# A change to a kernel

A Trainium2 kernel in raw Bass. Each change is traced through the code before it is run; then its result is given, and at the end why.

## The inputs

From the reference program:

~~~python
kernel_name = 'mk_recurrent_d1_jaxref_r8_073b31'
_drawn_inputs = setup_inputs
def setup_inputs(seed: int=0):
    np.random.seed(seed)
    _w = jnp.asarray
    def _L0_attn_setup():
        import jax, jax.numpy as jnp
        import numpy as np
        D_MODEL = 256
        NHEAD = 16
        LN_EPS = 1e-05
        key = jax.random.key(seed)
        ks = jax.random.split(key, 6)
        scale = 1.0 / np.sqrt(D_MODEL)
        return {'x': jax.random.normal(ks[0], (4, 512, D_MODEL), dtype=jnp.float32), 'Wq': jax.random.normal(ks[1], (D_MODEL, D_MODEL), dtype=jnp.float32) * scale, 'Wv': jax.random.normal(ks[2], (D_MODEL, D_MODEL), dtype=jnp.float32) * scale, 'Wg': jax.random.normal(ks[3], (D_MODEL, D_MODEL), dtype=jnp.float32) * scale, 'Wo': jax.random.normal(ks[4], (D_MODEL, D_MODEL), dtype=jnp.float32) * scale, 'beta': jnp.full((NHEAD,), -0.2, dtype=jnp.float32), 'ln_g': jnp.ones((D_MODEL,), dtype=jnp.float32), 'ln_b': jnp.zeros((D_MODEL,), dtype=jnp.float32)}
    _L0_attn_in = _L0_attn_setup()
    def _L0_ffn_setup():
        import jax, jax.numpy as jnp
        import numpy as np
        NUM_EXPERTS = 8
        TOP_K = 2
        key = jax.random.key(seed)
        ks = jax.random.split(key, 5)
        B, L, D, H = (2, 256, 256, 512)
        return {'layer_input': jax.random.normal(ks[0], (B, L, D), jnp.float32), 'router_weight': jax.random.normal(ks[1], (NUM_EXPERTS, D), jnp.float32) * 0.02, 'w_in': jax.random.normal(ks[2], (NUM_EXPERTS, 2 * H, D), jnp.float32) * 0.02, 'w_out': jax.random.normal(ks[3], (NUM_EXPERTS, D, H), jnp.float32) * 0.02, 'bias': jax.random.normal(ks[4], (D,), jnp.float32) * 0.02}
    _L0_ffn_in = _L0_ffn_setup()
    _d = {'L0_attn_x': _L0_attn_in['x'], 'L0_attn_Wq': _L0_attn_in['Wq'], 'L0_attn_Wv': _L0_attn_in['Wv'], 'L0_attn_Wg': _L0_attn_in['Wg'], 'L0_attn_Wo': _L0_attn_in['Wo'], 'L0_attn_beta': _L0_attn_in['beta'], 'L0_attn_ln_g': _L0_attn_in['ln_g'], 'L0_attn_ln_b': _L0_attn_in['ln_b'], 'L0_ffn_router_weight': _L0_ffn_in['router_weight'], 'L0_ffn_w_in': _L0_ffn_in['w_in'], 'L0_ffn_w_out': _L0_ffn_in['w_out'], 'L0_ffn_bias': _L0_ffn_in['bias']}
    _x0 = _d['L0_attn_x']
    _d['L0_attn_x'] = jax.random.normal(jax.random.fold_in(jax.random.key(seed), 1), (8, 512, 256), dtype=_x0.dtype)
    del _x0
    return _d
def setup_inputs(seed=0):
    import zlib
    import numpy as np
    out = dict(_drawn_inputs(seed))
    spreads = {'L0_attn_beta': (-0.20000000298023224, 0.6),
     'L0_attn_ln_g': (1.0, 0.6),
     'L0_attn_ln_b': (0.0, 0.8)}
    factors = {'L0_attn_Wq': 6.976,
     'L0_attn_Wv': 6.883,
     'L0_attn_Wg': 7.312,
     'L0_attn_Wo': 6.877,
     'L0_ffn_router_weight': 8.0,
     'L0_ffn_w_in': 8.0,
     'L0_ffn_w_out': 8.0,
     'L0_ffn_bias': 37.82}
    for name, (base, spread) in spreads.items():
        noise = np.random.default_rng([zlib.crc32(name.encode()), seed]).standard_normal(out[name].shape)
        drawn = base * np.exp(spread * noise) if base else spread * noise
        out[name] = jnp.asarray(drawn.astype(out[name].dtype))
    for name, factor in factors.items():
        out[name] = (out[name] * factor).astype(out[name].dtype)
    return out
~~~

## The kernel

This version passes the check below. Parts that the changes do not touch are left out, as marked.

~~~python
from contextlib import ExitStack
import numpy as np
import concourse.bass as bass
from concourse import mybir
F32, F16, I32 = mybir.dt.float32, mybir.dt.float16, mybir.dt.int32
ALU, ACT, AX = mybir.AluOpType, mybir.ActivationFunctionType, mybir.AxisListType
P = 128
B, S, D = 8, 512, 256
T = B * S
NT = T // P
KD = D // P
TPC = S // P
CH = B
NH = 16
E, HID, TOPK = 8, 512, 2
# ... lines 16 to 22 left out
ROW = D + META
EW = KD * 2 * HID + KH * D
EARLY = 6
CONVERT = 6
PIECES = 4
# ... lines 28 to 33 stand in the diff
WSCALE = 16.0
EPS = 1e-5
MASKED = -3.0e38
# ... lines 37 to 43 stand in the diff
    with eng.Fori(peeled, end - stride + 1, stride) as i:
        body(i)
def build(nc, x, wq, wv, wg, wo, beta, ln_g, ln_b, router, w_exp, bias, out):
    ctx = ExitStack()
    with ctx:
        def sb(name, shape, dt=F32):
            return ctx.enter_context(nc.sbuf_tensor(name, shape, dt))
# ... lines 51 to 54 left out
        w_raw = sb("w_raw", [P, E * EW])
        w_hi = w_raw[:, 0:E * EW // 2].bitcast(F16)
        w_lo = w_raw[:, E * EW // 2:E * EW].bitcast(F16)
        xst = w_raw[:, E * EW - NT * D:E * EW].rearrange("p (t d) -> p t d", d=D)
        rows_raw = sb("rows_raw", [P, NT * ROW])
        rows = rows_raw[:, :].rearrange("p (t r) -> p t r", r=ROW)
        xs_raw = sb("xs_raw", [P, NT * D])
        xnT = xs_raw[:, :].bitcast(F16).rearrange("p (c q n) -> p c q n", c=CH, q=2 * KD)
        s_all = xs_raw[:, :].rearrange("p (t d) -> p t d", d=D)
        WORK = 5 * KD * S + X_EARLY * TPC * D
        work = sb("work", [P, WORK])
# ... lines 66 to 75 left out
        x_early = work[:, at[0]:WORK].rearrange("p (t d) -> p t d", d=D)
# ... lines 77 to 95 left out
        y_in = [part(w_raw, TPC * TOPK * D).rearrange("p (t c d) -> p t c d", t=TPC, c=TOPK)
                for _ in range(CH)]
        x_late = part(w_raw, (CH - X_EARLY) * TPC * D).rearrange("p (t d) -> p t d", d=D)
        assert at[0] <= E * EW
        res = [a[:, :, 0, :] for a in y_in]
# ... lines 101 to 105 left out
        by_tile, by_expert = ((NT, E), "te"), ((GROUPS, E, GT), "get")
        e_of, lg_lo, lg, lg2, cand = [routing(*by_tile) for _ in range(5)]
        oh = [routing(*by_tile) for _ in range(TOPK)]
        run, slot_of = [routing(*by_expert) for _ in range(2)]
        seg = routing((E, GT), "et")
# ... lines 111 to 118 left out
        before = routing((P,), "k", dt=F16, words=P // 2)
# ... lines 120 to 123 left out
        wat_hi = sb("wat_hi", [P, 4, KD, D], F16)
        wat_lo = sb("wat_lo", [P, 4, KD, D], F16)
        rt_st = sb("rt_st", [P, KD, E])
        rt = sb("rt", [P, KD, 2, E], F16)
        ident32 = sb("ident32", [P, P])
        fill32 = sb("fill32", [P, ROW])
# ... lines 130 to 138 stand in the diff
        blk_row = sb("blk_row", [1, BLOCKS], I32)
        pos_i = [sb(f"pos_i{c}", [P, NT], I32) for c in range(TOPK)]
        bankA, bankB, bankC, bankD = [
            ctx.enter_context(nc.psum_tensor(f"bank{n}", [P, 2, 512], F32)) for n in "ABCD"]
        AB = [bankA, bankB]
# ... lines 144 to 147 left out
        x_loaded = [sem(f"x_loaded{i}") for i in range(2)]
# ... lines 149 to 151 left out
        consts, pool_step = sem("consts"), sem("pool_step")
# ... lines 153 to 155 left out
        bn_done, x_var, x_rstd, x_norm = map(sem, ("bn_done", "x_var", "x_rstd", "x_norm"))
        xt_ps, xt_hi_ready, xt_lo_ready = map(sem, ("xt_ps", "xt_hi_ready", "xt_lo_ready"))
        logits_done, lg_lo_ready, route_step, chosen_ready, ranks_done = map(
            sem, ("logits_done", "lg_lo_ready", "route_step", "chosen_ready", "ranks_done"))
# ... lines 160 to 168 left out
        w_hi_ready, w_lo_ready = sem("w_hi_ready"), sem("w_lo_ready")
        x_early_loaded, x_late_loaded = sem("x_early_loaded"), sem("x_late_loaded")
# ... lines 171 to 176 left out
        y_loaded = [sem(f"y_loaded{c}") for c in range(CH)]
        moe_sum, moe_silu, gated, res_ready, late_ready = map(
            sem, ("moe_sum", "moe_silu", "gated", "res_ready", "late_ready"))
        stored = sem("stored")
        x_v = x.rearrange("(t p) d -> p t d", p=P)
# ... lines 182 to 187 left out
        def _(sp):
            def load_x(g):
                for i in range(2):
                    if not isinstance(g, int) or g >= 2:
                        sp.wait_ge(x_loaded[i], g * 8)
                    sp.dma_start(xst[:, bass.ds(g * TPC + i * TPC, TPC), :],
                                 x_v[:, bass.ds(g * TPC + i * TPC, TPC), :]).then_inc(x_loaded[i], 16)
            repeat(sp, 2, CH, 2, load_x)
            def load_w(c):
                for i in range(PIECES):
                    if not isinstance(c, int) or i >= STAGES:
# ... lines 199 to 205 stand in the diff
            for e in range(E):
# ... lines 207 to 214 stand in the diff
                if not isinstance(b, int) or b >= 2:
                    sp.wait_ge(slot_t_ps, b - 1)
                    sp.wait_ge(meta_ready, b - 1)
                row = sp.value_load(blk_row[0:1, bass.ds(b, 1)], min_val=0, max_val=E * REGION // P)
                sp.dma_start(slot_in[i], slots_v[:, bass.ds(row, SB), :]).then_inc(slot_loaded[i], 16)
# ... lines 220 to 222 left out
            repeat(sp, 2, BLOCKS - 1, 2, two)
            load_slots(BLOCKS - 1, (BLOCKS - 1) % 2)
            sp.wait_ge(y_scattered[0], 16 * SB * ((BLOCKS + 1) // 2))
            sp.wait_ge(y_scattered[1], 16 * SB * (BLOCKS // 2))
            for c in range(CH):
                sp.dma_start(y_in[c], y_v[:, c * TPC:(c + 1) * TPC, :, :]).then_inc(y_loaded[c], 16)
# ... lines 229 to 238 stand in the diff
        def _(pool):
            n = [0]
            def step(ins):
                n[0] += 1
# ... lines 243 to 246 left out
            pool.nop().then_inc(consts, 1)
            pool.memset(neg_half[:, :], -0.5)
            pool.memset(spare[:, :], 0.0)
# ... lines 250 to 256 left out
            pool.nop().then_inc(consts, 1)
            def rstd(i, var_ready, count, out_ready):
                pool.wait_ge(var_ready, count)
                pool.tensor_scalar(stat[i][:, 2, :], mv[i][:, :, 0], -1.0, None, ALU.mult)
                step(pool.tensor_scalar(stat[i][:, 0, :], mv[i][:, :, 1], EPS, None, ALU.add))
# ... lines 262 to 269 stand in the diff
                      allow_small_or_imprecise_dtypes=True)
            pool.iota(blk_of[:, :], [[1, BLOCKS]], base=0, channel_multiplier=0,
                      allow_small_or_imprecise_dtypes=True)
            pool.iota(region[:, :], [[REGION, E]], base=0, channel_multiplier=0,
                      allow_small_or_imprecise_dtypes=True)
# ... lines 275 to 283 stand in the diff
                    bounds_check=SLOTS - 1, oob_is_err=False).then_inc(rows_scattered, 16)
            scatters = [(pos_i[k][:, t:t + 1], rows[:, t, :]) for t in range(NT) for k in range(TOPK)]
            def scatter(first, end):
                for a in range(first, end):
                    slot, row = scatters[a]
                    if a % (TOPK * GT) == 0:
                        pool.wait_ge(routed, a // (TOPK * GT) + 1)
                    pool.indirect_dma_start(
                        out=slots_dram, out_offset=bass.IndirectOffsetOnAxis(slot, 0), in_=row, in_offset=None,
                        bounds_check=SLOTS - 1, oob_is_err=False).then_inc(rows_scattered, 16)
            done = SCATTERS_FIRST
            scatter(0, done)
            for c in range(EARLY):
# ... lines 297 to 303 stand in the diff
            def meta(b, i, first):
                pool.wait_ge(slot_loaded[i], b * 8 + 16 if i == 0 else b * 8 + 8)
                if not first:
                    pool.wait_ge(y_sb, b - 1)
                    pool.wait_ge(y_scattered[i], b * 16 if i == 0 else b * 16 - 16)
                e_b = blk_e[:, bass.ds(b, 1)].to_broadcast([P, SB])
# ... lines 310 to 312 left out
                pool.tensor_tensor(spare[:, i:i + 1], spare[:, 6:7], spare[:, 6:7], ALU.add)
# ... lines 314 to 320 left out
                pool.tensor_tensor(gate_c[i][:, :], gate_c[i][:, :], slot_in[i][:, :, D + 2], ALU.add)
                pool.tensor_copy(dest[i][:, :], dest_f[i][:, :]).then_inc(meta_ready, 1)
            def scatter_y(b, i):
                pool.wait_ge(y_sb, b + 1)
                pool.wait_ge(meta_ready, b + 1)
                pool.tensor_tensor(spare[:, 2 + i:3 + i], spare[:, 6:7], spare[:, 6:7], ALU.add)
                for s in range(SB):
                    pool.indirect_dma_start(
                        out=y_dram, out_offset=bass.IndirectOffsetOnAxis(dest[i][:, s:s + 1], 0),
                        in_=ys[i][:, s, :], in_offset=None,
                        bounds_check=ROWS_OUT - 1, oob_is_err=False).then_inc(y_scattered[i], 16)
            pool.wait_ge(rows_scattered, 16 * N_SCATTERS)
# ... lines 333 to 335 left out
            with pool.Fori(2, BLOCKS - 2, 2) as b:
# ... lines 337 to 339 left out
                scatter_y(b, 0)
            meta(BLOCKS - 1, 0, False)
            scatter_y(BLOCKS - 2, 1)
            scatter_y(BLOCKS - 1, 0)
# ... lines 344 to 358 stand in the diff
            act.dma_start(rt_st[:, :, :], router).then_inc(rt_loaded, 16)
            for n, a in enumerate((wq, wv, wg, wo)):
                act.dma_start(wat_st[:, n, :, :], a.rearrange("(k p) d -> p k d", p=P))\
# ... lines 362 to 374 stand in the diff
                                          bias=stat[i][:, 2, j % TPC:j % TPC + 1],
                                          scale=stat[i][:, 1, j % TPC:j % TPC + 1])
                last.then_inc(x_norm, 1)
            def high_xt(g, i):
                act.wait_ge(xt_ps, g + 1)
                act.activation(xnT[:, g, 0:KD, :], AB[i][:, :, :], ACT.Copy).then_inc(xt_hi_ready, 1)
            def route(g):
                tiles = slice(g * GT, (g + 1) * GT)
                act.wait_ge(logits_done, (g + 1) * GC)
                act.activation(lg_lo[:, tiles, :], logits_ps[:, tiles, 1, :], ACT.Copy).then_inc(lg_lo_ready, 1)
            def route_gates(g):
# ... lines 386 to 394 stand in the diff
                if g == GC + 2:
                    route_gates(0)
            high_xt(CH - 1, 1)
            route(1)
            route_gates(1)
            def affine(c):
                act.wait_ge(zt_ps, c)
                if not isinstance(c, int) or c >= 2:
# ... lines 403 to 406 left out
            def split_p(c):
                if not isinstance(c, int) or c >= 2:
# ... lines 409 to 412 left out
            def convert_w(c, i):
                act.wait_ge(wst_loaded[i % STAGES], c * (PIECES // STAGES * 16) + (i // STAGES * 16 + 16))
                act.activation(w_hi[:, bass.ds((c * PIECES + i) * PIECE, PIECE)], wst[:, i % STAGES, :],
                               ACT.Copy, scale=WSCALE).then_inc(w_hi_ready, 1)
            def keep_s(c):
                act.wait_ge(o_ps, c)
# ... lines 419 to 425 stand in the diff
                    split_p(c)
                act.wait_ge(g_ps, c + 1)
                if later:
                    act.wait_ge(p_ready, KD * c)
# ... lines 430 to 435 stand in the diff
                for j in range(TPC):
                    last = act.activation(z[:, j, :], bankD[:, j // 2, j % 2 * D:j % 2 * D + D],
                                          ACT.Identity, bias=stat[0][:, 2, j:j + 1],
                                          scale=stat[0][:, 1, j:j + 1])
                last.then_inc(z_ready, 1)
                if later:
                    keep_s(c)
            repeat(act, 1, CONVERT, 1, recur)
            for c in range(CONVERT, EARLY):
                recur(c, convert=False)
# ... lines 446 to 450 left out
            def halves(b, i, first, last=False):
                for j in range(2):
# ... lines 453 to 457 left out
                    act.activation(sil[j], AB[j][:, :, 0:BLOCK], ACT.Silu,
                                   scale=1.0 / WSCALE).then_inc(sil_ready, 1)
                    act.wait_ge(g_ready, b * 2 + j + 1)
                    if first < 0:
                        act.wait_ge(y_ps, b - 1)
                    act.activation(g_hi[i][:, 2 * j:2 * j + 2, :], g32[j], ACT.Copy)\
# ... lines 464 to 469 stand in the diff
            act.activation(half_bias, half_bias, ACT.Copy, scale=0.5).then_inc(bias_halved, 1)
            halves(1, 1, 0)
            with act.Fori(2, BLOCKS - 2, 2) as b:
# ... lines 473 to 489 stand in the diff
        def _(dve):
            n = [0]
            def step(ins):
                n[0] += 1
                ins.then_inc(route_step, 1)
                dve.wait_ge(route_step, n[0])
            dve.wait_ge(rt_hi, 1)
            dve.scalar_tensor_tensor(rt[:, :, 1, :], rt_st[:, :, :], WSCALE, rt[:, :, 0, :],
                                     ALU.mult, ALU.subtract).then_inc(rt_split, 1)
# ... lines 499 to 517 stand in the diff
            def low_xt(g, i):
                dve.wait_ge(xt_hi_ready, g + 1)
# ... lines 520 to 527 stand in the diff
            def choose(g):
                tiles = slice(g * GT, (g + 1) * GT)
                def by_token(a):
                    return a[:, tiles].unsqueeze(2).to_broadcast([P, GT, E])
                lg_g, lg2_g, cand_g, e_g = lg[:, tiles, :], lg2[:, tiles, :], cand[:, tiles, :], e_of[:, tiles, :]
                dve.wait_ge(lg_lo_ready, g + 1)
                dve.wait_ge(consts, 3)
                step(dve.tensor_tensor(lg_g, logits_ps[:, tiles, 0, :], lg_lo[:, tiles, :], ALU.add))
                for c, src in enumerate((lg_g, lg2_g)):
                    step(dve.tensor_reduce(top[c][:, tiles], src, AX.X, ALU.max))
                    step(dve.tensor_tensor(cand_g, src, by_token(top[c]), ALU.is_equal))
                    step(dve.scalar_tensor_tensor(cand_g, cand_g, -16.0, e_g, ALU.mult, ALU.add))
                    step(dve.tensor_reduce(least[c][:, tiles], cand_g, AX.X, ALU.min))
                    step(dve.tensor_tensor(oh[c][:, tiles, :], cand_g, by_token(least[c]), ALU.is_equal))
                    if c == 0:
                        step(dve.scalar_tensor_tensor(lg2_g, oh[0][:, tiles, :], MASKED, lg_g,
                                                      ALU.mult, ALU.add))
                dve.tensor_tensor(chosen[:, g, :, :].rearrange("p e t -> p t e"), oh[0][:, tiles, :],
                                  oh[1][:, tiles, :], ALU.add).then_inc(chosen_ready, 1)
                dve.tensor_tensor(th[:, tiles], top[0][:, tiles], top[1][:, tiles], ALU.subtract)\
                   .then_inc(tops_ready, 1)
            def place(g):
                tiles = slice(g * GT, (g + 1) * GT)
                run_g, slot_g, cand_g = run[:, g, :, :], slot_of[:, g, :, :], cand[:, tiles, :]
                flat = "p e t -> p (e t)"
                dve.wait_ge(ranks_done, g + 1)
                step(dve.tensor_tensor_scan(run_g.rearrange(flat), seg[:, :, :].rearrange(flat),
                                            total_ps[:, g, :, :].rearrange(flat), 0.0, ALU.mult, ALU.add))
                step(dve.tensor_tensor(slot_g, run_g, total_ps[:, g, :, :], ALU.subtract))
                step(dve.tensor_tensor(slot_g, slot_g, rank_ps[:, g, :, :], ALU.add))
                start = region if g == 0 else base
                step(dve.tensor_tensor(slot_g, slot_g, start[:, :].unsqueeze(2).to_broadcast([P, E, GT]),
                                       ALU.add))
                for c in range(TOPK):
                    step(dve.tensor_tensor(cand_g, oh[c][:, tiles, :], slot_g.rearrange("p e t -> p t e"),
                                           ALU.mult))
                    step(dve.tensor_reduce(pos[c][:, tiles], cand_g, AX.X, ALU.add))
                    dve.tensor_copy(pos_i[c][:, tiles], pos[c][:, tiles])
                dve.tensor_copy(rows[:, tiles, D], least[0][:, tiles])
                dve.tensor_copy(rows[:, tiles, D + 3], tok_row[:, tiles])
                dve.wait_ge(th_ready, g + 1)
                dve.tensor_scalar(rows[:, tiles, D + 1], th[:, tiles], 1.0 / WSCALE, None, ALU.mult)
                dve.tensor_scalar(rows[:, tiles, D + 2], th[:, tiles], -0.5 / WSCALE, 0.5 / WSCALE,
                                  ALU.mult, ALU.add).then_inc(routed, 1)
# ... lines 572 to 586 stand in the diff
                step(dve.tensor_single_scalar(n_blk_i[:, :], n_blk_i[:, :], BLOCK.bit_length() - 1,
                                              ALU.logical_shift_right))
                step(dve.tensor_copy(n_blk[:, :], n_blk_i[:, :]))
                step(dve.tensor_tensor_scan(blk_end[:, :], seg[:, 0, 1:E + 1], n_blk[:, :], 0.0,
                                            ALU.mult, ALU.add))
                by_block = [P, BLOCKS, E]
                step(dve.tensor_tensor(blk_le[:, :, :], blk_end[:, :].unsqueeze(1).to_broadcast(by_block),
                                       blk_of[:, :].unsqueeze(2).to_broadcast(by_block), ALU.is_le))
                dve.tensor_tensor(blk_n[:, :, :], blk_le[:, :, :], n_blk[:, :].unsqueeze(1).to_broadcast(by_block),
                                  ALU.mult)
                step(dve.tensor_reduce(blk_e8[:, :], blk_le[:, :, :], AX.X, ALU.add))
                step(dve.tensor_reduce(blk_s[:, :], blk_n[:, :, :], AX.X, ALU.add))
                step(dve.tensor_tensor(blk_row_f[:, :], blk_of[:, :], blk_s[:, :], ALU.subtract))
                step(dve.scalar_tensor_tensor(blk_row_f[:, :], blk_e8[:, :], float(REGION // BLOCK), blk_row_f[:, :],
                                              ALU.mult, ALU.add))
                dve.tensor_scalar(blk_row[:, :], blk_row_f[0:1, :], float(SB), float(E * REGION // P), ALU.mult, ALU.min)
                step(dve.tensor_single_scalar(blk_e8[:, :], blk_e8[:, :], float(E - 1), ALU.min))
                dve.tensor_single_scalar(blk_off[:, :], blk_e8[0:1, :], float(EW), ALU.mult)
                dve.tensor_single_scalar(blk_e[:, :], blk_e8[:, :], -16.0, ALU.add)
                dve.tensor_tensor(pad_row[:, :], region[0:1, :], n_e[0:1, :], ALU.add).then_inc(blocks_ready, 1)
            dve.wait_ge(lam_ready, 1)
            def recur(c, convert=True):
                later = not isinstance(c, int) or c >= 1
                dve.wait_ge(v_ps, c + 1)
                if later:
                    dve.wait_ge(yt_ps, c)
                for m in range(KD):
                    last = dve.tensor_tensor_scan(states[:, m, :], cols[:, 3, m:m + 1].to_broadcast([P, S]),
                                                  bankA[:, m, :], 0.0, ALU.mult, ALU.add)
                last.then_inc(states_ready, 1)
                dve.wait_ge(q_ps, c + 1)
                dve.wait_ge(states_ready, c + 1)
                dve.scalar_tensor_tensor(states, bankB[:, :, :], 1.0 / WSCALE ** 2, states, ALU.mult, ALU.mult)\
                   .then_inc(prod_ready, 1)
# ... lines 621 to 627 stand in the diff
                else:
                    dve.wait_ge(x_var, CH)
                for j in range(TPC):
                    last = dve.bn_stats(bn[0][:, j, :], bankD[:, j // 2, j % 2 * D:j % 2 * D + D])
                last.then_inc(ybn_done, 1)
                dve.wait_ge(ybn_done, c + 1)
                if later:
                    dve.wait_ge(y_rstd, c)
                dve.memset(spare[:, 4:5], 0.0)
# ... lines 637 to 642 stand in the diff
                    dve.scalar_tensor_tensor(w_lo[:, piece], wst[:, i % STAGES, :], WSCALE, w_hi[:, piece],
                                             ALU.mult, ALU.subtract).then_inc(w_lo_ready, 1)
            def times_gate(c):
                for m in range(KD):
                    dve.wait_ge(w_ready, KD * (c - 1) + m + 1)
# ... lines 648 to 654 left out
            repeat(dve, 1, CONVERT, 1, recur)
            for c in range(CONVERT, EARLY):
                recur(c, convert=False)
            dve.wait_ge(rows_scattered, 16 * N_SCATTERS)
# ... lines 659 to 669 left out
            def gate_y(b, i, first):
# ... lines 671 to 674 left out
                for s in range(SB):
                    last = dve.scalar_tensor_tensor(ys[i][:, s, :], bankC[:, i, s * D:s * D + D],
                                                    gate_c[i][:, s:s + 1], half_bias,
                                                    ALU.mult, ALU.add)
# ... lines 679 to 689 left out
            with dve.Fori(2, BLOCKS - 2, 2) as b:
# ... lines 691 to 697 left out
            def sum_y(c):
                dve.wait_ge(y_loaded[c], 16)
                dve.tensor_tensor(res[c], y_in[c][:, :, 0, :], y_in[c][:, :, 1, :], ALU.add)\
                   .then_inc(moe_sum, 1)
            def finish(c):
                dve.wait_ge(moe_silu, c + 1)
# ... lines 704 to 723 stand in the diff
        @block.tensor
        def _(pe):
            def three(out_ap, pairs, hi_l, lo_l, hi_r, lo_r):
                todo = [(a(k), b(k)) for k in pairs for a, b in ((hi_l, hi_r), (hi_l, lo_r), (lo_l, hi_r))]
                for n, (lhsT, rhs) in enumerate(todo):
                    last = pe.matmul(out_ap, lhsT, rhs, start=(n == 0), stop=(n == len(todo) - 1))
                return last
            pe.wait_ge(consts, 2)
            def transpose_x(g, i):
                pe.wait_ge(x_norm, g + 1)
                if g >= 2:
                    pe.wait_ge(xt_lo_ready, g - 1)
                for j in range(TPC):
                    for k in range(KD):
                        last = pe.transpose(AB[i][:, k, j * P:j * P + P],
                                            rows[:, g * TPC + j, k * P:k * P + P], ident32[:, :])
                last.then_inc(xt_ps, 1)
            def route_x(g):
                pe.wait_ge(xt_lo_ready, g + 1)
                for j in range(TPC):
                    dst = logits_ps[:, g * TPC + j, :, :].rearrange("p h e -> p (h e)")
# ... lines 745 to 749 left out
            def count_ranks(g):
                pe.wait_ge(chosen_ready, g + 1)
                chosen_g = chosen[:, g, :, :].rearrange("p e t -> p (e t)")
                pe.matmul(rank_ps[:, g, :, :].rearrange("p e t -> p (e t)"), before[:, :], chosen_g,
                          start=True, stop=True)
                pe.matmul(total_ps[:, g, :, :].rearrange("p e t -> p (e t)"), ones16[:, :], chosen_g,
                          start=True, stop=True).then_inc(ranks_done, 1)
            transpose_x(0, 0)
            pe.wait_ge(rt_split, 1)
            for g in range(1, CH):
                transpose_x(g, g % 2)
                if g == GC + 1:
                    count_ranks(0)
                route_x(g - 1).then_inc(logits_done, 1)
            route_x(CH - 1).then_inc(logits_done, 1)
            def project(bank, a, c):
                for m in range(KD):
                    last = three(bank[:, m, :], range(KD),
                                 lambda k: wat_hi[:, a, k, m * P:m * P + P],
                                 lambda k: wat_lo[:, a, k, m * P:m * P + P],
                                 lambda k: xnT[:, bass.ds(c, 1), k, :].rearrange("p a n -> p (a n)"),
                                 lambda k: xnT[:, bass.ds(c, 1), KD + k, :].rearrange("p a n -> p (a n)"))
                return last
            def transpose_z(c, after_blocks=False):
# ... lines 774 to 776 left out
                for j in range(TPC):
# ... lines 778 to 781 left out
            def project_out(c):
                pe.wait_ge(p_lo_ready, KD * c)
                for j in range(TPC):
# ... lines 785 to 791 left out
            def recur(c, after_blocks=False):
                later = not isinstance(c, int) or c >= 1
                if after_blocks:
                    pe.wait_ge(g_ready, 2 * BLOCKS)
                    pe.wait_ge(y_sb, BLOCKS)
                elif later:
                    pe.wait_ge(states_ready, c)
                project(bankA, 1, c).then_inc(v_ps, 1)
                if later:
                    pe.wait_ge(prod_ready, c)
                project(bankB, 0, c).then_inc(q_ps, 1)
                if later:
                    transpose_z(c, after_blocks)
                else:
                    count_ranks(1)
                if not isinstance(c, int) or c >= 2:
                    pe.wait_ge(s_ready, c - 1)
                project(bankC, 2, c).then_inc(g_ps, 1)
                pe.wait_ge(prod_ready, c + 1)
                if later:
                    pe.wait_ge(w_ready, KD * c)
                for j in range(TPC):
                    for m in range(KD):
                        last = pe.transpose(bankD[:, j // 2, j % 2 * D + m * P:j % 2 * D + m * P + P],
                                            states[:, m, j * P:j * P + P], ident32[:, :])
                last.then_inc(yt_ps, 1)
                if later:
                    pe.wait_ge(gate_ready, c + 1)
                    project_out(c)
            repeat(pe, 1, EARLY, 1, recur)
            def weights_at(b):
                return pe.value_load(blk_off[0:1, bass.ds(b, 1)], min_val=0, max_val=(E - 1) * EW)
# ... lines 824 to 832 left out
            def hidden(b, i, j, off, first):
                if not first:
                    pe.wait_ge(g_ready, b * 2 - 1 + j)
                for m in (2 * j, 2 * j + 1):
                    for half in range(2):
                        col = half * HID + m * P
                        last = three(AB[j][:, m % 2, half * BLOCK:half * BLOCK + BLOCK], range(KD),
                                     lambda k: w_hi[:, bass.ds(off + (k * 2 * HID + col), P)],
                                     lambda k: w_lo[:, bass.ds(off + (k * 2 * HID + col), P)],
# ... lines 842 to 844 left out
            def outputs(b, i, off, first):
# ... lines 846 to 848 left out
                for s in range(SB):
                    last = three(bankC[:, i, s * D:s * D + D], range(KH),
                                 lambda k: g_hi[i][:, k, s * P:s * P + P],
                                 lambda k: g_lo[i][:, k, s * P:s * P + P],
                                 lambda k: w_hi[:, bass.ds(off + (KD * 2 * HID + k * D), D)],
                                 lambda k: w_lo[:, bass.ds(off + (KD * 2 * HID + k * D), D)])
# ... lines 855 to 864 left out
            pe.wait_ge(w_lo_ready, CONVERT * PIECES)
            pe.wait_ge(z_ready, EARLY)
            pe.wait_ge(s_ready, EARLY - 1)
# ... lines 868 to 870 left out
            with pe.Fori(2, BLOCKS - 2, 2) as b:
# ... lines 872 to 875 left out
            recur(EARLY, True)
            for c in range(EARLY + 1, CH):
                recur(c)
            transpose_z(CH)
            project_out(CH)
_OUT_SHAPE = (B, S, D)
def kernel(L0_attn_x, L0_attn_Wq, L0_attn_Wv, L0_attn_Wg, L0_attn_Wo, L0_attn_beta, L0_attn_ln_g,
# ... lines 883 to 892 left out
    arrays = {
# ... lines 894 to 896 left out
        "beta": column(np.repeat(np.asarray(L0_attn_beta), D // NH)),
# ... lines 898 to 910 left out
~~~

## The check

Each version is built for the chip and then run in the instruction-level simulator with its race detector on. The run must end, and the outputs must be finite and agree with the reference within bounds. A version can fail by a data race, a semaphore race, a deadlock, NaN or inf, wrong values, a read of memory that it has not written, or a refusal by the build. The simulator fills memory that was never written with NaN and refuses most reads of bytes that still belong to an earlier tile.

## Change 1, to the kernel above

~~~diff
--- before.py
+++ after.py
@@ -28,6 +28,8 @@
 PIECE = E * EW // (CONVERT * PIECES)
 STAGES = 4
 X_EARLY = 4
+AHEAD = 4
+X_POOL = 6
 GROUPS = 2
 GT = NT // GROUPS
 GC = CH // GROUPS
@@ -37,7 +39,8 @@
 ROWS_OUT = TOPK * T
 NO_ROW = float(ROWS_OUT + 1)
 N_SCATTERS = TOPK * NT
-SCATTERS_FIRST = 22
+SCATTERS_FIRST = 18
+SCATTERS_EACH = 11
 def repeat(eng, peeled, end, stride, body):
     for i in range(0, peeled, stride):
         body(i)
@@ -130,9 +133,9 @@
         cols = sb("cols", [P, 4, KD])
         neg_half = sb("neg_half", [P, TPC])
         spare = sb("spare", [P, 7])
-        bn = [sb(f"bn{i}", [P, TPC, 6]) for i in range(2)]
-        mv = [sb(f"mv{i}", [P, TPC, 2]) for i in range(2)]
-        stat = [sb(f"stat{i}", [P, 3, TPC]) for i in range(2)]
+        bn = [sb(f"bn{i}", [P, TPC, 6]) for i in range(AHEAD)]
+        mv = [sb(f"mv{i}", [P, TPC, 2]) for i in range(AHEAD)]
+        stat = [sb(f"stat{i}", [P, 3, TPC]) for i in range(AHEAD)]
         pad_row = sb("pad_row", [1, E], I32)
         blk_e = sb("blk_e", [P, BLOCKS])
         blk_off = sb("blk_off", [1, BLOCKS], I32)
@@ -199,7 +202,7 @@
                         sp.wait_ge(w_lo_ready, c * PIECES + (i + 1 - STAGES))
                     sp.dma_start(wst[:, i % STAGES, :], w_exp_v[:, bass.ds(c * PIECES + i, 1), :].rearrange(
                         "p a w -> p (a w)")).then_inc(wst_loaded[i % STAGES], 16)
-            repeat(sp, 1, CONVERT, 1, load_w)
+            load_w(0)
             sp.wait_ge(blocks_ready, 1)
             no_tokens = fill32[:, :].unsqueeze(1).to_broadcast([P, SB, ROW])
             sp.dma_start(slots_v[:, E * REGION // P:, :], no_tokens).then_inc(pads_filled, 16)
@@ -207,8 +210,8 @@
                 row = sp.value_load(pad_row[0:1, e:e + 1], min_val=0, max_val=SLOTS - BLOCK)
                 sp.dma_start(slots_dram[bass.ds(row, BLOCK), :].rearrange("(s p) r -> p s r", p=P),
                              no_tokens).then_inc(pads_filled, 16)
-            sp.wait_ge(w_lo_ready, CONVERT * PIECES)
-            sp.dma_start(x_early, x_v[:, 0:X_EARLY * TPC, :]).then_inc(x_early_loaded, 16)
+            with sp.Fori(1, CONVERT) as c:
+                load_w(c)
             sp.wait_ge(pads_filled, 16 * (E + 1))
             sp.wait_ge(rows_scattered, 16 * N_SCATTERS)
             def load_slots(b, i):
@@ -229,10 +232,10 @@
                 if c == X_EARLY - 1:
                     sp.dma_start(x_late, x_v[:, X_EARLY * TPC:, :]).then_inc(x_late_loaded, 16)
             for c in range(CH):
-                if c < X_EARLY:
+                if c < X_POOL:
                     sp.wait_ge(res_ready, c + 1)
                 else:
-                    sp.wait_ge(late_ready, c + 1 - X_EARLY)
+                    sp.wait_ge(late_ready, c + 1 - X_POOL)
                 sp.dma_start(out_v[:, c * TPC:(c + 1) * TPC, :], res[c]).then_inc(stored, 16)
             sp.wait_ge(stored, 16 * CH)
         @block.gpsimd
@@ -262,8 +265,8 @@
                 step(pool.tensor_tensor(stat[i][:, 1, :], stat[i][:, 0, :], neg_half[:, :], ALU.pow))
                 pool.tensor_tensor(stat[i][:, 2, :], stat[i][:, 2, :], stat[i][:, 1, :],
                                    ALU.mult).then_inc(out_ready, 1)
-            rstd(0, x_var, 1, x_rstd)
-            rstd(1, x_var, 2, x_rstd)
+            for g in range(AHEAD - 1):
+                rstd(g, x_var, g + 1, x_rstd)
             pool.iota(e_of[:, :, :], [[0, NT], [1, E]], base=0, channel_multiplier=0,
                       allow_small_or_imprecise_dtypes=True)
             pool.iota(tok_row[:, :], [[2 * P, NT]], base=1, channel_multiplier=2,
@@ -275,9 +278,10 @@
             step(pool.memset(seg[:, :, :], 1.0))
             step(pool.memset(seg[:, :, 0:1], 0.0))
             pool.nop().then_inc(consts, 1)
-            for g in range(2, CH):
-                pool.wait_ge(x_norm, g - 1)
-                rstd(g % 2, x_var, g + 1, x_rstd)
+            for g in range(AHEAD - 1, CH):
+                if g >= AHEAD:
+                    pool.wait_ge(x_norm, g + 1 - AHEAD)
+                rstd(g % AHEAD, x_var, g + 1, x_rstd)
             def scatter(slot, row):
                 pool.indirect_dma_start(
                     out=slots_dram, out_offset=bass.IndirectOffsetOnAxis(slot, 0), in_=row, in_offset=None,
@@ -297,7 +301,7 @@
                 if c >= 1:
                     pool.wait_ge(z_ready, c)
                 rstd(0, y_var, c + 1, y_rstd)
-                end = SCATTERS_FIRST + (N_SCATTERS - SCATTERS_FIRST) * (c + 1) // EARLY
+                end = min(done + SCATTERS_EACH, N_SCATTERS)
                 scatter(done, end)
                 done = end
             n_meta = n[0]
@@ -344,15 +348,18 @@
             n[0] += 3 * BLOCKS
             pool.wait_ge(x_early_loaded, 16)
             def add_x(c):
+                if c == X_EARLY:
+                    pool.wait_ge(x_late_loaded, 16)
+                x_c = (x_early[:, c * TPC:(c + 1) * TPC, :] if c < X_EARLY else
+                       x_late[:, (c - X_EARLY) * TPC:(c - X_EARLY + 1) * TPC, :])
                 pool.wait_ge(gated, c + 1)
-                pool.tensor_tensor(res[c], res[c], x_early[:, c * TPC:(c + 1) * TPC, :], ALU.add)\
-                    .then_inc(res_ready, 1)
+                pool.tensor_tensor(res[c], res[c], x_c, ALU.add).then_inc(res_ready, 1)
             for c in range(EARLY, CH):
                 pool.wait_ge(z_ready, c)
                 rstd(0, y_var, c + 1, y_rstd)
                 if c == EARLY:
                     add_x(0)
-            for c in range(1, X_EARLY):
+            for c in range(1, X_POOL):
                 add_x(c)
         @block.scalar
         def _(act):
@@ -362,13 +369,16 @@
                    .then_inc(wat_loaded, 16)
             for n, a in enumerate((beta, ln_g, ln_b)):
                 act.dma_start(cols[:, n, :], a).then_inc(cols_loaded, 16)
+            act.wait_ge(consts, 2)
+            act.activation(spare[:, 3:4], spare[:, 2:3], ACT.Silu)
             act.wait_ge(rt_loaded, 16)
             act.activation(rt[:, :, 0, :], rt_st[:, :, :], ACT.Copy, scale=WSCALE).then_inc(rt_hi, 1)
             act.wait_ge(cols_loaded, 48)
             act.activation(cols[:, 3, :], cols[:, 0, :], ACT.Tanh, scale=0.5).then_inc(lam_th, 1)
             act.wait_ge(wat_loaded, 64)
             act.activation(wat_hi[:, :, :, :], wat_st, ACT.Copy, scale=WSCALE).then_inc(wat_hi_ready, 1)
-            def norm_x(g, i):
+            def norm_x(g):
+                i = g % AHEAD
                 act.wait_ge(x_rstd, g + 1)
                 for j in range(g * TPC, (g + 1) * TPC):
                     last = act.activation(rows[:, j, 0:D], xst[:, j, :], ACT.Identity,
@@ -386,9 +396,9 @@
                 tiles = slice(g * GT, (g + 1) * GT)
                 act.wait_ge(tops_ready, g + 1)
                 act.activation(th[:, tiles], th[:, tiles], ACT.Tanh, scale=0.5 / WSCALE).then_inc(th_ready, 1)
-            norm_x(0, 0)
+            norm_x(0)
             for g in range(1, CH):
-                norm_x(g, g % 2)
+                norm_x(g)
                 high_xt(g - 1, 1 - g % 2)
                 if g == GC + 1:
                     route(0)
@@ -419,7 +429,11 @@
                 act.activation(s_all[:, bass.ds(c * TPC - TPC, TPC), :].rearrange("p t d -> p (t d)"),
                                bankC[:, :, :].rearrange("p a b -> p (a b)"), ACT.Copy,
                                scale=1.0 / WSCALE).then_inc(s_ready, 1)
-            def recur(c, convert=True):
+            def silu_moe(*chunks):
+                for c in chunks:
+                    act.wait_ge(moe_sum, c + 1)
+                    act.activation(res[c], res[c], ACT.Silu).then_inc(moe_silu, 1)
+            def recur(c, convert=True, between=()):
                 later = not isinstance(c, int) or c >= 1
                 if later:
                     affine(c)
@@ -430,6 +444,7 @@
                 act.activation(gate, bankC[:, :, :], ACT.Silu, scale=1.0 / WSCALE).then_inc(gate_ready, 1)
                 for i in range(PIECES if convert else 0):
                     convert_w(c, i)
+                silu_moe(*between)
                 act.wait_ge(y_rstd, c + 1)
                 if later:
                     act.wait_ge(zt_ps, c)
@@ -464,6 +479,8 @@
                        .then_inc(g_hi_ready, 1)
             act.wait_ge(rows_scattered, 16 * N_SCATTERS)
             act.dma_start(half_bias, bias).then_inc(bias_loaded, 16)
+            act.wait_ge(w_lo_ready, CONVERT * PIECES)
+            act.dma_start(x_early, x_v[:, 0:X_EARLY * TPC, :]).then_inc(x_early_loaded, 16)
             high_slots(0, 0, True)
             halves(0, 0, 1)
             act.wait_ge(bias_loaded, 16)
@@ -473,17 +490,12 @@
                 halves(b, 0, -1)
                 halves(b + 1, 1, -1)
             halves(BLOCKS - 1, 0, -1, True)
-            def silu_moe(*chunks):
-                for c in chunks:
-                    act.wait_ge(moe_sum, c + 1)
-                    act.activation(res[c], res[c], ACT.Silu).then_inc(moe_silu, 1)
             recur(6, False)
             silu_moe(0, 1)
-            recur(7, False)
-            silu_moe(2)
+            recur(7, False, between=(2, 3))
             affine(CH)
             split_p(CH)
-            silu_moe(3, 4, 5, 6)
+            silu_moe(4, 5, 6)
             keep_s(CH)
             silu_moe(7)
         @block.vector
@@ -499,19 +511,17 @@
             dve.wait_ge(lam_th, 1)
             dve.tensor_scalar(cols[:, 3, :], cols[:, 3, :], 0.5, 0.5, ALU.mult, ALU.add)\
                .then_inc(lam_ready, 1)
-            def stats_x(g, i):
-                dve.wait_ge(x_loaded[i], (g * 8 + 16) if i == 0 else (g * 8 + 8))
-                later = not isinstance(g, int) or g >= 2
-                if later:
-                    dve.wait_ge(x_var, g - 1)
+            def stats_x(g):
+                i = g % AHEAD
+                dve.wait_ge(x_loaded[g % 2], g // 2 * 16 + 16)
+                if g >= AHEAD:
+                    dve.wait_ge(x_var, g + 1 - AHEAD)
                 for j in range(TPC):
-                    last = dve.bn_stats(bn[i][:, j, :],
-                                        xst[:, bass.ds(g * TPC + j, 1), :].rearrange("p a d -> p (a d)"))
+                    last = dve.bn_stats(bn[i][:, j, :], xst[:, g * TPC + j, :])
                 last.then_inc(bn_done, 1)
                 dve.wait_ge(bn_done, g + 1)
-                if later:
-                    dve.wait_ge(x_rstd, g - 1)
-                dve.memset(spare[:, 4 + i:5 + i], 0.0)
+                if g >= AHEAD:
+                    dve.wait_ge(x_rstd, g + 1 - AHEAD)
                 for j in range(TPC):
                     last = dve.bn_aggr(mv[i][:, j, :], bn[i][:, j, :])
                 last.then_inc(x_var, 1)
@@ -520,8 +530,8 @@
                 dve.tensor_tensor(xnT[:, g, KD:2 * KD, :], AB[i][:, :, :], xnT[:, g, 0:KD, :],
                                   ALU.subtract).then_inc(xt_lo_ready, 1)
             dve.wait_ge(consts, 2)
-            stats_x(0, 0)
-            stats_x(1, 1)
+            for g in range(AHEAD - 1):
+                stats_x(g)
             dve.wait_ge(wat_hi_ready, 1)
             dve.scalar_tensor_tensor(wat_lo[:, :, :, :], wat_st, WSCALE, wat_hi[:, :, :, :],
                                      ALU.mult, ALU.subtract).then_inc(wat_lo_ready, 1)
@@ -572,15 +582,14 @@
                 if g == 0:
                     step(dve.tensor_tensor(base[:, :], region[:, :], run[:, 0, :, GT - 1], ALU.add))
             for g in range(CH):
-                if g + 2 < CH:
-                    stats_x(g + 2, g % 2)
+                if g + AHEAD - 1 < CH:
+                    stats_x(g + AHEAD - 1)
                 low_xt(g, g % 2)
                 if g == GC:
                     choose(0)
                 if g == GC + 1:
                     place(0)
             choose(1)
-            place(1)
             def list_blocks():
                 step(dve.tensor_tensor(n_e[:, :], run[:, 0, :, GT - 1], run[:, 1, :, GT - 1], ALU.add))
                 step(dve.tensor_scalar(n_blk_i[:, :], n_e[:, :], float(BLOCK - 1), None, ALU.add))
@@ -621,7 +630,7 @@
                 if later:
                     times_gate(c)
                 else:
-                    list_blocks()
+                    place(1)
                 dve.wait_ge(yt_ps, c + 1)
                 if later:
                     dve.wait_ge(y_var, c)
@@ -637,6 +646,8 @@
                 for j in range(TPC):
                     last = dve.bn_aggr(mv[0][:, j, :], bn[0][:, j, :])
                 last.then_inc(y_var, 1)
+                if not later:
+                    list_blocks()
                 for i in range(PIECES if convert else 0):
                     dve.wait_ge(w_hi_ready, c * PIECES + (i + 1))
                     piece = bass.ds((c * PIECES + i) * PIECE, PIECE)
@@ -704,20 +715,21 @@
                 dve.wait_ge(s_ready, c + 1)
                 dve.tensor_tensor(res[c], res[c], s_all[:, c * TPC:(c + 1) * TPC, :], ALU.mult)\
                    .then_inc(gated, 1)
-                if c >= X_EARLY:
+                if c >= X_POOL:
                     dve.wait_ge(gated, c + 1)
                     dve.wait_ge(x_late_loaded, 16)
                     dve.tensor_tensor(res[c], res[c], x_late[:, (c - X_EARLY) * TPC:(c - X_EARLY + 1) * TPC, :],
                                       ALU.add).then_inc(late_ready, 1)
             recur(6, False)
-            sum_y(0)
-            sum_y(1)
+            for c in range(4):
+                sum_y(c)
             finish(0)
             recur(7, False)
-            sum_y(2)
-            finish(1)
+            for c in range(1, 4):
+                finish(c)
+            sum_y(4)
             times_gate(CH)
-            for c in range(3, CH):
+            for c in range(5, CH):
                 sum_y(c)
                 finish(c - 1)
             finish(CH - 1)
~~~

### Trace

1. The diff, in order.
   - Constants: `AHEAD = 4`, `X_POOL = 6`, `SCATTERS_FIRST` 22 to 18, new `SCATTERS_EACH = 11`.
   - `bn`, `mv`, `stat`: two copies each become four.
   - SP: `load_w(0)`, then the wait on `blocks_ready` and the pad DMAs, then `load_w(1..5)`. The `x_early` DMA leaves SP. Output waits split at chunk 6.
   - Pool: `rstd(0..2)` before the iotas and 3..7 after. Scatter ends change. `add_x` covers chunks 0..5, reading `x_late` from chunk 4.
   - ACT: a Silu on `spare[:, 2:3]` into `spare[:, 3:4]`; `norm_x(g)` on `g % AHEAD`; the `x_early` DMA; `silu_moe` moved, and `recur` gains a `between` argument.
   - DVE: `stats_x(g)` three chunks ahead, its `memset` of `spare` removed. `place(1)` moves into `recur(0)` after `prod_ready`, in place of `list_blocks()`. `list_blocks()` moves behind `y_var`. `sum_y`/`finish` are reordered.

2. Statistics ring. SP loads pairs g=0,2,4,6, and `x_loaded[i]` gains 16 per pair. Chunk 0 waits for 16, chunk 3 for 3//2*16+16=32, chunk 7 for 64. These equal the old values.
   - Slot reuse of `bn`: `stats_x(4)` waits `x_var >= 1`, so the aggregation of chunk 0 is done. `stats_x(7)` waits for 4, which covers chunk 3.
   - Slot reuse of `mv`: the wait `x_rstd >= g - 3` covers `rstd(g-4)`.
   - Slot reuse of `stat`: pool waits `x_norm >= g - 3` for g>=4, which is `norm_x(g-4)`. Closed by `pool.wait_ge(x_norm, g + 1 - AHEAD)`.
   - The removed `memset` touched only `spare[:, 4:6]`; the bn_done wait before `bn_aggr` remains.

3. Can the deeper ring lock? At DVE g=0, `stats_x(3)` waits for nothing but the load. At g=4, `stats_x(7)` waits `x_rstd >= 4`, and pool's `rstd(3)` waits on another engine only for `x_var` 4. ACT `norm_x(5)` and `norm_x(6)`, ahead of `route(0)` and `route_gates(0)`, need statistics issued at DVE g=2 and g=3, before `choose(0)` and `place(0)`. No cycle.

4. The new Silu. It waits `consts >= 2`. Pool issues `pool.memset(spare[:, :], 0.0)` before the second `pool.nop().then_inc(consts, 1)`. The Trainium skill's PSUM page warns that an increment on a nop is not a completion signal. Lines 250 to 256 between them are left out, so whether a `step` wait covers the memset cannot be closed either way. The later pool writes to columns 2 and 3 in `scatter_y` follow `y_sb`, which depends on later ACT work.

5. SP reorder. `load_w(0)` fills four stages. `blocks_ready` now comes from DVE `recur(0)` after `y_var`. That path needs PE for chunk 0, ACT only for work ahead of its `recur`, pool only for work ahead of its `y_rstd`, and no weight piece. DVE converts pieces 0..3 after `list_blocks()`, then SP goes on: c=1, i=0 waits `w_lo_ready >= 1`. No cycle.

6. `place(1)` after `prod_ready`. It reads PSUM: `total_ps[:, g, :, :]` in the scan and the subtract, and `rank_ps[:, g, :, :]` in the add. Which bank holds them? Lines 144 to 147, which place them, are left out, but the printed code narrows it.
   - `bankA` to `bankD` are each `[P, 2, 512]` F32, 4096 bytes per partition. Four make 16384 bytes, all of the PSUM partition by the Trainium skill's PSUM page. So rank and total lie inside one of the four.
   - Banks A and B: in PE `recur(0)`, `project(bankA, 1, c)` and `project(bankB, 0, c)` write all 512 columns of both halves, then `count_ranks(1)` writes rank and total. Placed there, it would destroy projections that DVE may still have to read.
   - Bank C: after `count_ranks(1)`, PE at c=0 goes straight to `project(bankC, 2, c)`, the `s_ready` wait applying only for c>=2. In the passing version `place(1)` read the ranks with nothing holding that write back. A version that passes the race detector cannot have them there.
   - Bank D is what remains. Sizes agree: logits 32*2*8=512 words fill one 2 KiB bank, and rank plus total 2*(2*8*16)=512 words fill the other.

7. Does anything hold PE's write to bank D behind `place(1)`? PE `recur(0)` does `project(bankC...)`, `pe.wait_ge(prod_ready, c + 1)`, skips the `w_ready` wait because `later` is false, and runs `pe.transpose(bankD[:, j // 2, j % 2 * D + m * P:...], ...)`. For j=0..3, m=0..1 this covers columns 0..511 of both halves.
   - Before the change, `place(1)` came ahead of DVE `recur(0)`, and its steps wait for completion. Its PSUM reads were over before `prod_ready` rose to 1. That was the edge.
   - Now DVE raises `prod_ready` to 1 on its product and only then enters `place(1)`, whose first line waits `ranks_done >= 2`. PE raised that before its bank C projection.
   - After `prod_ready` = 1, DVE reads `total_ps` and `rank_ps` while PE may write all of bank D. `place(1)` increments `route_step` and `routed`; PE waits on neither there. DVE's wait `yt_ps >= 1` comes after `place(1)` and orders only the later `bn_stats`.
   - Could bank C's 2*2*3=12 matmuls delay PE enough? If the product finishes late, they may already be done when `prod_ready` rises. In any case elapsed time is no ordering edge. The suspicion stands: the DVE reads and TensorE writes share a bank and its quadrants, unordered.

8. Remaining places.
   - Scatter ends: 18, 29, 40, 51, 62, 64, 64. `a=32` waits `routed >= 2` in pool's c=1 trip, and `place(1)` sits in DVE `recur(0)`. Closed.
   - `x_early` on ACT follows `w_lo_ready >= 24` and the scatter count; pool waits `x_early_loaded`.
   - Stores: chunks 0..5 wait `res_ready` 1..6, chunks 6 and 7 wait `late_ready` 1 and 2, matching six `add_x` and two DVE adds.
   - `silu_moe(2, 3)` inside `recur(7)` needs `moe_sum` 4, given by the four `sum_y` before `finish(0)`. `silu_moe(4)` needs `sum_y(4)`, placed before `times_gate(CH)`. Closed.

9. Weighing. The nop question in step 4 is open and rests on unseen lines. Step 7 is a lost ordering edge on every schedule: moving `place(1)` behind `prod_ready` frees PE to overwrite bank D while ranks and totals are read. The expected failure is a data race on PSUM bank D in chunk 0, between PE's `states` transposes and DVE's `place(1)`; any wrong slots would come only after it.

Verdict before the run: it fails with a data race (chance of passing: 5 in 100).

### Result

The version failed with a data race.

~~~text
PsumBankConflict: PSUM bank conflict (core 0): PE WRITE(bankD) and the earlier DVE READ(bankD) both use PSUM bank 7, partitions 0-31, and nothing orders them: the earlier instruction is DVE instruction #122 and engine PE is only synchronized with DVE instructions through #121.
Prior Instruction I-1466 : DVE TensorScalarPtr wait:S[ranks_done]>=2 out=[dt.float32@w_raw_set+9600:[[24576, 128], [1, 128]]] in=[dt.float32@w_raw_set+9984:[[24576, 128], [1, 128]], 0, dt.float32@bankD_set+896:[[1024, 128], [1, 128]]] op0=AluOpType.mult reverse0=False op1=AluOpType.add reverse1=False apply_transpose=False is_tensor_scalar_addr=False is_scalar_tensor_tensor=True is_tensor_tensor_scan=True negate_second_output=False  update:S[route_step]++1
Current Instruction I-2136 :  PE Matmult out=[dt.float32@bankD_set+512:[[1024, 128], [1, 128]]] in=[dt.float32@ident32_set:[[128, 128], [1, 128]], dt.float32@work_set+256:[[9216, 128], [1, 128]]] start_tensor_calc=True stop_tensor_calc=True is_transpose=True tile_size=(128, 128) tile_position=(0, 0) 
~~~

## Trying a fix

Step 7 found this: DVE #122 is the scan of `place(1)`, waiting `ranks_done` >= 2 and reading `total_ps` at bankD+896; PE's I-2136 transposes `states` into bankD+512, the same bank 7, known synchronized only through #121. PE's first transposes need an edge from the end of `place(1)`; its `routed` increment supplies one.

~~~diff
--- before.py
+++ after.py
@@ -823,4 +823,6 @@
                 if later:
                     pe.wait_ge(w_ready, KD * c)
+                else:
+                    pe.wait_ge(routed, 2)
                 for j in range(TPC):
                     for m in range(KD):
~~~

`routed` reaches 2 only after the completion waits of every PSUM-reading step in `place(1)`, so the chunk 0 transposes follow those reads. `place(1)` needs `ranks_done` 2, raised earlier by PE, and `th_ready` 2, raised by ACT before its `recur`; no cycle forms. `list_blocks()` reads no printed PSUM operand. Left-out scratch layout, the nop before the new Silu and the later reordered chunks could still hide a second fault, but their printed waits look sufficient. Chance of passing: 84 in 100.

The patched version passed the check.

The patched version passed the simulator's check and was not run on a chip. The run bears out the forecast that the printed waits suffice. The patch cures the fault but adds more order than needed: the transposes need an edge only from the third step of `place(1)`, the last that reads PSUM, not from its end, and `routed` rises after the `th_ready` wait and the position steps. The chunk 0 transposes therefore lose their overlap with that tail, while the projection into bank C can still overlap it.

## Why change 1 failed

The rule comes from the Trainium skill's PSUM page: two engines on one bank and quadrant need an order, whatever the bytes. Before the change, `prod_ready` gave it, because each `step` of `place(1)` had completed before DVE reached the product. On a chip, accesses that overlap would raise `PSUM_COLLISION` with mostly wrong reads, and late reads would find transposed data instead of totals (not run).

The trace in hindsight. The verdict was right, and step 7 decided it: "DVE reads `total_ps` and `rank_ps` while PE may write all of bank D". Step 6 placed the ranks by elimination, because their placement is left out, and leaned on the earlier version passing the race detector; the message confirms bank D for the totals, which the scan reads. Step 3 is false in "`stats_x(3)` waits for nothing but the load": it also has `dve.wait_ge(bn_done, g + 1)`, here 4, met by DVE's own `bn_stats`, so no lock follows. Step 4 rested on left-out lines. The patched version keeps the Silu unchanged and passed in the simulator, which says nothing of the nop on a chip.

To carry over. When a block that reads or writes PSUM is moved past a semaphore increment on its engine, check whether another engine's wait on that increment was what kept its accesses out of the same bank and quadrant.
